# A change to a kernel

A Trainium2 kernel in raw Bass. Each change is traced through the code before it is run; then its result is given, and at the end why.

## The kernel

This version passes the check below. Parts that the changes do not touch are left out, as marked.

~~~python
from contextlib import ExitStack
import concourse.bass as bass
from concourse import mybir
ALU = mybir.AluOpType
ACT = mybir.ActivationFunctionType
F32 = mybir.dt.float32
I32 = mybir.dt.int32
U32 = mybir.dt.uint32
F16 = mybir.dt.float16
BF16 = mybir.dt.bfloat16
AX = mybir.AxisListType.X
P = 128
U = 4
Q = 16
EPS = 1e-5
def hold(eng, sem, value, alone=False):
    if isinstance(value, int):
        if value > 0:
            eng.wait_ge(sem, value)
        return
    eng.wait_ge(sem, value)
    if alone:
        eng.nop(nofuse=True)
def pool_hold(pool, sem, value):
    hold(pool, sem, value, alone=True)
# ... lines 26 to 60 left out
def gnn(nc, x, src, dst, edge_attr, W1f, b1f, W2f, b2f, W1b, b1b, W2b, b2b, W1n, b1n, W2n, b2n, out):
# ... lines 62 to 65 left out
    CE = P * U
    NCH = -(-E // CE)
    NCH += NCH % 2
    TILES = NCH * U
# ... lines 70 to 72 left out
    WB = 4
    WIN = WB * P
    GB = 16
    SLACK = 12
    BIG = float(1 << 20)
    CW = 2
    WC = 8
    REACH = 11
    CTILES = NCH * CW
    RING = NCH // 2
    BITS = 16
# ... lines 84 to 101 left out
    NBLK = NT // P
    NG = NBLK // GB
    WORDS = NBLK // BITS
    assert NBLK % BITS == 0 and WORDS == NCH // 2 and U * WORDS <= 512
# ... lines 106 to 116 left out
    with ExitStack() as ctx:
# ... lines 118 to 122 left out
        bank = [ctx.enter_context(nc.psum_tensor(f"bank{i}", [P, 512], F32)) for i in range(8)]
        ident = sb("ident", [P, P])
        before = sb("before", [P, U, P])
# ... lines 126 to 147 left out
        node_sums = sb("node_sums", [P, NBLK + WC, D])
        base_row = sb("base_row", [P, TILES], I32)
        hot_at = sb("hot_at", [P, NCH, U])
        steps = sb("steps", [P, WIN], F16)
# ... lines 152 to 165 left out
        def last_group(t, buf, store):
            full, rest = divmod(N - (NG - 1) * GB * P, P)
            at = (NG - 1) * GB * P
            whole = t[at:at + full * P, :].rearrange("(b p) d -> p b d", p=P)
            pairs = [(buf[:, 0:full, :], whole), (buf[0:rest, full:full + 1, :], t[at + full * P:N, :].unsqueeze(1))]
# ... lines 171 to 175 left out
        def front():
            with ExitStack() as lctx:
# ... lines 178 to 183 left out
                def carve(shape, dt=F32, size=4):
                    n = shape[1] * (shape[2] if len(shape) == 3 else 1)
                    words = -(-n * size // 32) * 8
                    t = scratch[:, taken[0]:taken[0] + words]
                    taken[0] += words
                    assert taken[0] <= (NBLK + WC - SCRATCH) * D
                    t = (t if dt == F32 else t.bitcast(dt))[0:shape[0], 0:n]
                    return t.rearrange("p (a b) -> p a b", a=shape[1]) if len(shape) == 3 else t
                nat = [carve([NCH, CE], I32), carve([NCH, CE], I32)]
                nat_f = [carve([NCH, CE]), carve([NCH, CE])]
                near, near_f = carve([NCH, WH], I32), carve([NCH, WH])
                run_a, run_b, spot, behind = (carve([NCH, WH]) for _ in range(4))
                spare0, spare1 = carve([NCH, WH]), carve([NCH, WH])
                nat_words = taken[0]
                lane_i, lane_nat = carve([NCH, CE], I32), carve([NCH, CE], F16, 2)
                base_nat, base_ok = carve([NCH, U], I32), carve([NCH, U], I32)
                due, base_near, base_off = (carve([NCH, U]) for _ in range(3))
                col_f, row_part, place, lane = (carve([P, NCH, U]) for _ in range(4))
                rel, is_pad, window, wrel, pw, deg, first_of, words, found, slot, rel_chunk = (
                    carve([P, TILES]) for _ in range(11))
                totals = carve([P, NCH, U])
                part2, part3, part4 = (carve([P, NCH]) for _ in range(3))
                rel_i, blk_i, bit_i, found_i, act_i = (carve([P, TILES], I32) for _ in range(5))
                act16 = carve([P, TILES], BF16, 2)
                blocks, groups, digit_i = (carve([P, NCH, U], I32) for _ in range(3))
                place_nat, slot_nat = carve([NCH, CE], F16, 2), carve([NCH, CE], F16, 2)
                order_bad, order_any = carve([NCH, 3]), carve([NCH, 1])
                top, bads, bad = carve([P, 3]), carve([P, 3]), carve([P, 1])
# ... lines 212 to 222 stand in the diff
                neg_lane_no2 = carve([P, 1])
                taken[0] = 0
                chosen = [carve([P, U, WORDS]) for _ in range(2)]
                vals = carve([P, TILES, V], BF16, 2)
                pick = [carve([P, U, CW * P], BF16, 2) for _ in range(2)]
                packed = carve([P, CTILES, V])
                assert taken[0] <= nat_words
                ring = [tmp(f"ring{q}", [P, U, D]) for q in range(RING)]
                into = tmp("into", [P, TILES, WB])
                into_c = tmp("into_c", [P, CTILES, WC])
                lane_at, lane_c_at = tmp("lane_at", [P, TILES]), tmp("lane_c_at", [P, CTILES])
                base_c_row = tmp("base_c_row", [1, CTILES], I32)
                lane_no, one = tmp("lane_no", [P, P]), tmp("one", [P, 1])
                eps16 = tmp("eps16", [P, 1])
                off = tmp("off", [P, U, P])
                lanes, spread = pair("lanes", [P, U, P]), pair("spread", [P, U * WB * D])
                late = [tmp(f"late{q}", [P, CW, D]) for q in range(LATE)]
# ... lines 240 to 245 left out
                    return handle
                (consts_ready, loaded, drawn, ids_in, pads_in, pad_written, emptied, halo_in, turned, ids_out, base_in,
                 ich, counted, nat_ready, runs_ready, bad_ready, place_ready, get_ready) = (fsem(n) for n in (
# ... lines 249 to 258 stand in the diff
                kept = [fsem(f"kept{q}") for q in range(GATHERS)]
                rows_in = [fsem(f"rows_in{h}") for h in range(2)]
                gathered = [fsem(f"gathered{q}") for q in range(GATHERS)]
                stored = [fsem(f"stored{j}") for j in range(STORES)]
# ... lines 263 to 275 left out
                def tiles_of(k):
                    return CW if k else U
# ... lines 278 to 282 left out
                def added_by(k, chunks):
                    return sum(tiles_of(j) * NCH for j in range(k)) + tiles_of(k) * chunks
                def early(c):
# ... lines 286 to 291 stand in the diff
                        def numbers(out, pattern, base=0, mult=0):
                            return nc.gpsimd.iota(out, pattern, base=base, channel_multiplier=mult,
                                                  allow_small_or_imprecise_dtypes=True)
# ... lines 295 to 302 left out
                        numbers(spot, [[1, WH]])
                        numbers(behind, [[-1, WH]], WH)
                        numbers(trash[:, :], [[0, 1]], N, 1)
                        numbers(half[:, :], [[0, U // 2], [1, 2]])
# ... lines 307 to 312 stand in the diff
                        nc.gpsimd.affine_select(out=lower, in_=lower, compare_op=ALU.is_gt, fill=0.0,
                                                base=0, pattern=[[1, P]], channel_multiplier=-1).then_inc(consts_ready, 1)
                        nc.gpsimd.affine_select(out=before[:, :, :], in_=before[:, :, :], compare_op=ALU.is_gt, fill=0.0,
# ... lines 316 to 330 left out
                        for n in range(NCH, 3 * NCH):
# ... lines 332 to 340 left out
                            for j in range(CW):
                                pool.indirect_dma_start(
                                    row[:, j, :], None, means[k - 1],
                                    bass.IndirectOffsetOnAxis(get_c[:, CW * c + j:CW * c + j + 1].bitcast(U32), 0)
                                ).then_inc(gathered[c % GATHERS], 16)
                    @block.vector
                    def _(dve):
# ... lines 348 to 362 left out
                        v.memset(one[:, :], 1.0)
# ... lines 364 to 372 left out
                        step(v.tensor_scalar(base_nat.unsqueeze(2), firsts, 7, None, ALU.arith_shift_right))
# ... lines 374 to 411 left out
                        step(v.tensor_tensor(out=run_b[:, 0:CE], in0=near_f[:, main], in1=near_f[:, 2 * HALO:], op=ALU.is_equal))
# ... lines 413 to 419 left out
                        def rows_of(out, ids):
                            assert P == 128 and GB == 16
                            at = tuple(slice(0, m) for m in out.shape)
                            lo7, lo11, part = (t[at] for t in (blocks, groups, row_part))
# ... lines 424 to 445 left out
                        v.tensor_scalar(lane_at[:, :], flat(lane), -2.0, None, ALU.mult)
                        step(v.scalar_tensor_tensor(out=hot, in0=is_pad, scalar=-BIG, in1=rel, op0=ALU.mult, op1=ALU.add))
                        v.tensor_scalar(place, hot_at[:, :, :], -1.0, float(WIN), ALU.max, ALU.min).then_inc(place_ready, 1)
# ... lines 449 to 451 left out
                        step(v.scalar_tensor_tensor(out=pw, in0=is_pad, scalar=0.0, in1=act_i.bitcast(F32),
                                                    op0=ALU.is_equal, op1=ALU.mult))
# ... lines 454 to 456 left out
                        for m in range(3):
                            ins = v.scalar_tensor_tensor(out=marks[:, :, m], in0=wrel, scalar=float(m), in1=pw,
                                                         op0=ALU.is_equal, op1=ALU.mult)
                        step(ins)
                        dve.wait_ge(turned, 4)
                        for u in range(U):
# ... lines 463 to 471 stand in the diff
                                                    op0=ALU.mult, op1=ALU.add))
                        step(v.reciprocal(share, deg))
                        for m in range(WB):
                            ins = v.scalar_tensor_tensor(out=into[:, :, m], in0=window, scalar=float(m), in1=share,
                                                         op0=ALU.is_equal, op1=ALU.mult)
# ... lines 477 to 480 left out
                        step(v.tensor_scalar(words, found_i, 0.0, None, ALU.add))
                        rows_of(get_row[:, :, :], get[SRC][:, :, :])
                        rows_of(put_row[:, :, :], col[SRC][:, :, :])
                        step(v.tensor_scalar(trash_i, trash[:, :].unsqueeze(2), 0.0, None, ALU.add))
                        rows_of(trash_row[:, :].unsqueeze(2), trash_i)
                        dve.wait_ge(marked, NCH)
                        step(v.tensor_copy(table_i, bank[7][:, 1:1 + WORDS]))
                        v.tensor_scalar(hi_i, table_i, 8, None, ALU.arith_shift_right)
                        step(v.tensor_scalar(lo_i, table_i, 255, None, ALU.bitwise_and))
                        v.tensor_scalar(table16[0], lo_i, 0.0, None, ALU.add)
                        v.tensor_scalar(table16[1], hi_i, 256.0, None, ALU.mult).then_inc(table_ready, 1)
# ... lines 492 to 502 left out
                        step(v.tensor_tensor(out=by_chunk(rel_chunk), in0=bases,
                                             in1=bases[:, :, 0:1].broadcast_to([P, NCH, U]), op=ALU.subtract))
                        step(v.tensor_tensor(out=vals[:, :, 4], in0=rel_chunk, in1=window, op=ALU.add))
                        step(v.scalar_tensor_tensor(out=vals[:, :, 5], in0=is_pad, scalar=0.0, in1=deg,
# ... lines 507 to 513 stand in the diff
                                    in1=bank[2 + h][:, u * WORDS:(u + 1) * WORDS], op0=ALU.is_equal, op1=ALU.mult,
                                    accum_out=found[:, c * U + u:c * U + u + 1])
                            ins.then_inc(chosen_ready, 1)
                        dve.wait_ge(chosen_ready, NCH)
                        step(v.tensor_scalar(found_i, found, 0.0, None, ALU.add))
                        step(v.tensor_tensor(out=found_i, in0=found_i, in1=bit_i, op=ALU.arith_shift_right))
                        step(v.tensor_scalar(act_i, found_i, 1, None, ALU.bitwise_and))
                        v.tensor_scalar(act16, act_i, 0.0, None, ALU.add).then_inc(act_ready, 1)
                        v.tensor_scalar(inactive[:, :], act_i, -1.0, 1.0, ALU.mult, ALU.add)
                        dve.wait_ge(ranked, 1)
# ... lines 524 to 536 left out
                        for c in range(NCH):
                            h = c % 2
                            hold(dve, packed_ready, c - 1)
                            for u in range(U):
                                ins = v.tensor_scalar(pick[h][:, u, :], steps[:, 0:CW * P],
                                                      slot[:, c * U + u:c * U + u + 1], None, ALU.is_equal)
# ... lines 543 to 552 left out
                        v.tensor_tensor(out=base_c_row[:, :].rearrange("p (c j) -> p c j", j=CW),
                                        in0=rel_row.rearrange("p (c j) -> p c j", j=CW),
                                        in1=bases[0:1, :, 0:1].broadcast_to([1, NCH, CW]), op=ALU.add
                                        ).then_inc(rel_row_ready, 1)
                        v.tensor_scalar(lane_c_at[:, :], packed[:, :, 3], -2.0, None, ALU.mult)
# ... lines 558 to 567 left out
                        for m in range(WC):
                            ins = v.scalar_tensor_tensor(out=into_c[:, :, m], in0=win_c, scalar=float(m), in1=share_c,
                                                         op0=ALU.is_equal, op1=ALU.mult)
# ... lines 571 to 573 left out
                        for i, over_it in enumerate((WIN, CW * P + 1, WC)):
# ... lines 575 to 578 left out
                        v.tensor_scalar(flag[:, :], bank[3][0:1, 0:1], 0.0, None, ALU.is_equal).then_inc(list_ready, 1)
                        def products(n):
# ... lines 581 to 584 left out
                                v.tensor_tensor(out=late[c % LATE][:, :, :], in0=late[c % LATE][:, :, :], in1=early(c),
                                                op=ALU.subtract).then_inc(diff_ready, 1)
                                dve.wait_ge(diff_ready, c + 1)
# ... lines 588 to 593 stand in the diff
                                            op=ALU.mult).then_inc(spread_ready, 1)
                        def adds(n):
                            k, c = divmod(n, NCH)
                            t, w, row = (CW, WC, base_c_row) if k else (U, WB, base_row)
# ... lines 598 to 608 left out
                        def wide(t):
                            return t.unsqueeze(2).broadcast_to([P, GB, D])
# ... lines 611 to 653 left out
                    def _(pe):
# ... lines 655 to 667 left out
                        pe.wait_ge(place_ready, 1)
                        for u in range(U):
                            ins = nc.tensor.transpose(bank[U + u][0:NCH, 0:P], place[:, :, u], ident[:, :])
                        ins.then_inc(turned, 1)
# ... lines 672 to 692 stand in the diff
                        nc.tensor.matmul(bank[4][:, 0:TILES], lower, act16, start=True, stop=True)
                        nc.tensor.matmul(bank[5][:, 0:TILES], ones16, act16, start=True, stop=True).then_inc(ranked, 1)
                        pe.wait_ge(slot_ready, 1)
# ... lines 696 to 698 left out
                        for c in range(NCH):
                            pe.wait_ge(pick_ready, c + 1)
                            for j in range(CW):
                                b, t = divmod(c * CW + j, PACK)
# ... lines 703 to 714 left out
                        for n in range(3 * NCH):
                            h, k = n % 2, n // NCH
                            t, w = (CW, WC * D) if k else (U, WB * D)
# ... lines 718 to 720 left out
                            for u in range(t):
                                ins = nc.tensor.matmul(bank[h][:, u * w:(u + 1) * w], lanes[h][:, u, :],
# ... lines 723 to 725 left out
                    def _(sp):
                        whole = (NCH - 1) * CE
                        for k, ids in ((SRC, src), (DST, dst)):
                            sp.dma_start(nat[k][0:NCH - 1, :], ids[0:whole].rearrange("(c e) -> c e", e=CE)
                                         ).then_inc(ids_in, 16)
                            sp.dma_start(nat[k][NCH - 1:NCH, 0:E - whole], ids[whole:E].unsqueeze(0)).then_inc(ids_in, 16)
# ... lines 732 to 747 left out
                        sp.dma_start(base_row[:, :], base_dram.unsqueeze(0).broadcast_to([P, TILES])
# ... lines 749 to 752 left out
                        def keep(n):
                            q = n % GATHERS
                            sp.wait_ge(*landed(n))
                            hold(sp, kept[q], 16 * (n // GATHERS))
                            sp.dma_start(rows0[:, n, :], ring[n % RING][:, :, :].rearrange("p u d -> p (u d)")
# ... lines 758 to 764 stand in the diff
                        sp.dma_start(place_dram, place_nat).then_inc(ids_out, 16)
                        while saved < RING:
                            keep(saved)
# ... lines 768 to 806 left out
                    def _(act):
                        act.wait_ge(emptied, 6)
                        for dst_t, src_t in (
# ... lines 810 to 813 left out
                            (b1e[0:H, :], b1f.unsqueeze(1)), (b1e[H:, :], b1b.unsqueeze(1)),
                            (b1nn[0:H, :], b1n.unsqueeze(1)), (b1nn[H:, :], b1n.unsqueeze(1)),
                            (b2e[:, 0:D], b2f.unsqueeze(0)), (b2e[:, D:], b2b.unsqueeze(0)),
                            (b2nn[:, :, :], b2n.unsqueeze(0).unsqueeze(0).broadcast_to([P, Q, D])),
                        ):
# ... lines 819 to 834 stand in the diff
                        done = 0
# ... lines 836 to 846 stand in the diff
                            nc.scalar.activation(lanes[h][:, 0:t, :], off[:, 0:t, :], ACT.Relu, bias=one[:, 0:1],
                                                 scale=-1.0).then_inc(lanes_ready, 1)
                        def square(g):
                            act.wait_ge(z_ready, g + 1)
                            nc.scalar.activation(sq[:, :, :], z[:, :, :], ACT.Square).then_inc(sq_ready, 1)
                        def root(g):
                            act.wait_ge(var_ready, g + 1)
                            nc.scalar.activation(rs[:, :], var[:, :], ACT.Sqrt, bias=eps16[:, 0:1],
                                                 scale=1.0 / D).then_inc(rs_ready, 1)
# ... lines 856 to 879 left out
        def clear_first():
            first_zeroed = sem("first_zeroed")
            with nc.Block() as block:
                @block.sync
                def _(sp):
                    sp.dma_start(table[0].rearrange("(p r) d -> p (r d)", p=P).rearrange("p (a b) -> p a b", b=ZW),
                                 zeros[:, :].unsqueeze(1).broadcast_to([P, 2 * W0 * NT // P // ZW, ZW])
# ... lines 887 to 889 left out
        def same_id(rows, k, c):
            return dict(in0=rows.rearrange("p (u j) -> p u j", u=U),
                        in1=get_col(k, c).broadcast_to([P, U, P]), op=ALU.is_equal)
        def get_col(k, c):
            return col[k][:, bass.ds(c, 1), :].rearrange("p a u -> p (a u)").unsqueeze(2)
        def layer(k):
# ... lines 896 to 903 left out
            with ExitStack() as lctx:
# ... lines 905 to 918 left out
                rows_in, gathered, scattered = lsem("rows_in", 2), lsem("gathered", 2), lsem("scattered", 2)
# ... lines 920 to 923 left out
                with nc.Block() as block:
                    @block.sync
                    def _(sp):
# ... lines 927 to 929 left out
                        def body(c, h, j):
                            hold(sp, same_ready, c - 1)
                            sp.dma_start(rows[h][:, :], row_of[DST][bass.ds(c, 1), :].broadcast_to([P, CE])
                                         ).then_inc(rows_in[h], 16)
# ... lines 934 to 940 left out
                    def _(dve):
# ... lines 942 to 948 left out
                        def body(c, h, j):
# ... lines 950 to 955 left out
                            hold(dve, rows_in[h], 16 * (j + 1))
# ... lines 957 to 973 left out
                            else:
# ... lines 975 to 980 left out
                                if k == 1:
                                    chain.step(nc.vector.tensor_tensor(
                                        out=cnt[:, :].unsqueeze(2), in0=g[:, :, D:D + 1], in1=g[:, :, o + D:o + D + 1],
# ... lines 984 to 990 left out
                                nc.vector.tensor_tensor(out=vals[h][:, :, :], in0=vals[h][:, :, :],
                                                        in1=r.unsqueeze(2).broadcast_to([P, U, D]),
# ... lines 993 to 1069 left out
        def nodes_y():
            with ExitStack() as lctx:
# ... lines 1072 to 1083 left out
                with nc.Block() as block:
# ... lines 1085 to 1101 left out
                    def _(dve):
                        chain = Chain(dve, ych, 10)
                        v = nc.vector
                        def body(c, h, j, parts):
                            chain.body(c)
                            s = slice(0, parts)
                            def wide(t):
                                return t.unsqueeze(2).broadcast_to([parts, Q, D])
                            hold(dve, nodes_in[h], 64 * (j + 1))
                            t = ta[h][s, :, :]
                            chain.step(v.tensor_tensor(out=q1[h][s, :].unsqueeze(2), in0=t[:, :, D:W0],
# ... lines 1113 to 1135 left out
                    def _(act):
                        def body(c, h, j, parts):
                            s = slice(0, parts)
                            hold(act, z_ready, c + 1)
                            nc.scalar.activation(sq[h][s, :, :], z[h][s, :, :], ACT.Square).then_inc(sq_ready, 1)
                            hold(act, var_ready, c + 1)
                            nc.scalar.activation(rs[h][s, :], var[h][s, :], ACT.Sqrt, bias=eps[s, 0:1],
                                                 scale=1.0 / D).then_inc(rs_ready, 1)
# ... lines 1144 to 1149 left out
        def edges_general():
            with ExitStack() as lctx:
# ... lines 1152 to 1160 left out
                rows_in, attrs_in, gathered = ([sem(f"{n}{h}") for h in range(2)] for n in ("e_rows_in", "e_attrs_in", "e_gathered"))
# ... lines 1162 to 1169 left out
                with nc.Block() as block:
                    @block.sync
                    def _(sp):
                        def body(c, h, j):
                            hold(sp, same_ready, c - 1)
                            for k in (SRC, DST):
                                sp.dma_start(rows[k][h][:, :], row_of[k][bass.ds(c, 1), :].broadcast_to([P, CE])
                                             ).then_inc(rows_in[h], 16)
                            hold(sp, turned, c - 1)
                            if isinstance(c, int) and c == NCH - 1:
                                sp.dma_start(feat[h][:, 0:TAILT, 2 * D:], attr_tail).then_inc(attrs_in[h], 16)
                                sp.dma_start(feat[h][0:TAILP, TAILT:TAILT + 1, 2 * D:], edge_attr[E - TAILP:E, :]
                                             .unsqueeze(1)).then_inc(attrs_in[h], 16)
# ... lines 1183 to 1187 left out
                    def _(pool):
                        def body(s, h, j, gather=True, scatter=True):
# ... lines 1190 to 1195 left out
                            for u in range(U):
                                for k, at in ((DST, 0), (SRC, D)):
                                    if gather:
                                        pool.indirect_dma_start(
                                            feat[h][:, u, at:at + D], None, y_table,
                                            bass.IndirectOffsetOnAxis(ix_get[k][h][:, u:u + 1].bitcast(U32), 0)
                                        ).then_inc(gathered[h], 16)
                                for k, at in ((DST, 0), (SRC, D)):
                                    if scatter:
                                        pool_hold(pool, scattered[k], 16 * (U * (s - 2) + u))
                                        pool.indirect_dma_start(
                                            flow_rows, bass.IndirectOffsetOnAxis(ix_put[k][h][:, u:u + 1].bitcast(U32), 0),
                                            sums[h][:, u, at:at + D], None, compute_op=ALU.add).then_inc(scattered[k], 16)
# ... lines 1209 to 1220 left out
                    def _(dve):
# ... lines 1222 to 1228 left out
                        def body(c, h, j):
# ... lines 1230 to 1235 left out
                            hold(dve, rows_in[h], 32 * (j + 1))
# ... lines 1237 to 1260 left out
                    def _(pe):
                        def body(c, h, j):
# ... lines 1263 to 1282 left out
                            for u in range(U):
                                for k, at in ((DST, 0), (SRC, D)):
                                    ins = nc.tensor.matmul(bank[6 + h][:, u * 2 * D + at:u * 2 * D + at + D],
                                                           same[k][h][:, u, :], flow[h][:, u, at:at + D],
# ... lines 1287 to 1290 left out
                    def _(act):
                        def body(c, h, j):
# ... lines 1293 to 1297 left out
                            nc.scalar.activation(hid[h][:, :], bank[2 + h][:, :], ACT.Relu, bias=b1e[:, 0:1]
# ... lines 1299 to 1305 left out
        def set_window(hot, c, u):
            return nc.vector.tensor_scalar(hot[:, u, :], steps[:, :], hot_at[:, bass.ds(c, 1), u:u + 1].squeeze(1),
                                           None, ALU.is_equal)
        def sum_windows(hot, parts, banks, w):
            for u in range(U):
                for m in range(WB):
                    at = ((u % 2) * WB + m) * W0
                    for i, part in enumerate(parts):
                        ins = nc.tensor.matmul(banks[u // 2][:, at:at + w], hot[:, u, m * P:(m + 1) * P],
                                               part[:, u, 0:w], start=(i == 0), stop=(i == len(parts) - 1))
            return ins
        def add_window(added, banks, base, u, w):
            t = node_sums[:, bass.ds(base, WB), 0:w]
            at = (u % 2) * WB * W0
            nc.vector.tensor_tensor(
                out=t, in0=t, in1=banks[u // 2][:, at:at + WB * W0].rearrange("p (m w) -> p m w", w=W0)[:, :, 0:w],
                op=ALU.add).then_inc(added, 1)
        def edges_fast():
            with ExitStack() as lctx:
# ... lines 1325 to 1330 left out
                at, y_win, pick = pair("at", [P, CE], F16), pair("y_win", [P, U, WB, D]), pair("pick", [P, WB, CE], BF16)
# ... lines 1332 to 1339 left out
                y_src = [buf(f"y_src{q}", [P, CW, D]) for q in range(AHEAD)]
                slot_at, unpack = pair("slot_at", [P, CE], F16), pair("unpack", [P, CW, CE], BF16)
                s_rest, s_parts = buf("s_rest", [P, CW, D]), [buf(f"s_part{i}", [P, CW, D], BF16) for i in range(3)]
                slot_of = buf("slot_of", [P, CW])
# ... lines 1344 to 1352 left out
                rows_in, attrs_in, scattered, at_in, y_in = (
                    [sem(f"h_{n}{h}") for h in range(2)]
                    for n in ("rows_in", "attrs_in", "scattered", "at_in", "y_in"))
# ... lines 1356 to 1377 left out
                with nc.Block() as block:
                    @block.sync
                    def _(sp):
                        def body(c, h, j, q, r):
# ... lines 1382 to 1385 left out
                            sp.dma_start(at[h][:, :], place_dram[bass.ds(c, 1), :].broadcast_to([P, CE])
# ... lines 1387 to 1393 left out
                            sp.dma_start(slot_at[h][:, :], slot_dram[bass.ds(c, 1), :].broadcast_to([P, CE])
                                         ).then_inc(slot_in[h], 16)
                            hold(sp, turned, c - 1, alone=True)
                            if known(c, lambda c: c == NCH - 1):
                                sp.dma_start(feat[h][:, 0:TAILT, 2 * D:], attr_tail).then_inc(attrs_in[h], 16)
                                sp.dma_start(feat[h][0:TAILP, TAILT:TAILT + 1, 2 * D:], edge_attr[E - TAILP:E, :]
                                             .unsqueeze(1)).then_inc(attrs_in[h], 16)
# ... lines 1401 to 1404 left out
                            sp.dma_start(rows[h][:, :], row_of[SRC][bass.ds(c, 1), :].broadcast_to([P, CE])
                                         ).then_inc(rows_in[h], 16)
                        edges_over(sp, body)
                    @block.gpsimd
                    def _(pool):
                        for n in range(NCH + AHEAD):
                            m = n - AHEAD
                            if n < NCH:
                                hold(pool, s_rest_ready, n - AHEAD + 1)
                                for j in range(CW):
                                    pool.indirect_dma_start(
                                        y_src[n % AHEAD][:, j, :], None, means[2],
                                        bass.IndirectOffsetOnAxis(get_c[:, CW * n + j:CW * n + j + 1].bitcast(U32), 0)
# ... lines 1418 to 1431 left out
                    def _(dve):
# ... lines 1433 to 1437 left out
                        for j in range(CW):
# ... lines 1439 to 1443 left out
                        def all_tiles(t):
                            return t.unsqueeze(1).broadcast_to([1, U, 2 * D])
# ... lines 1446 to 1452 left out
                        for h in range(2):
                            v.memset(mid_[h][:, :, 2 * D:], 0.0)
                            setup.step(v.memset(lo[h][:, :, 2 * D:], 0.0))
                            setup.step(v.tensor_scalar(hi[h][:, :, 2 * D:], weight[:, :].unsqueeze(1).broadcast_to(
                                [P, U, 1]), 0.0, None, ALU.add))
                        setup.step(v.tensor_scalar(twice[:, :], weight[:, :], 2.0, None, ALU.mult))
                        def unpack_hots(c, h, j):
                            hold(dve, slot_in[h], 16 * (j + 1))
                            hold(dve, turned, c - 1)
                            for a in range(CW):
                                ins = v.tensor_scalar(unpack[h][:, a, :], slot_at[h][:, :], slot_of[:, a:a + 1], None,
                                                      ALU.is_equal)
# ... lines 1465 to 1474 left out
                        def over_row(t):
                            return t[:, :].unsqueeze(2).broadcast_to([P, U, D])
# ... lines 1477 to 1555 left out
                        def same_ids(c, h, j):
                            hold(dve, rows_in[h], 16 * (j + 1))
                            halves = [P, 2, 2, 2 * P]
                            v.tensor_tensor(
# ... lines 1560 to 1562 left out
                                op=ALU.is_equal).then_inc(same_ready, 1)
# ... lines 1564 to 1670 left out
                    def _(act):
                        def split(c, h):
                            hold(act, flow_mm, c + 1)
                            hold(act, windowed, c - 1)
                            nc.scalar.activation(hi[h][:, :, 0:2 * D], flow_bank[:, 0:U * 2 * D].rearrange(
                                "p (u w) -> p u w", u=U), ACT.Relu).then_inc(hi_ready, 1)
# ... lines 1677 to 1699 left out
                        def square0(c):
                            hold(act, z0_ready, c + 1)
                            nc.scalar.activation(sq0[:, :, :], z0[:, :, :], ACT.Square).then_inc(sq0_ready, 1)
# ... lines 1703 to 1753 left out
        def nodes_out(fast):
            n = "s" if fast else "n"
            tail_parts = P if fast else TAILN
            with ExitStack() as lctx:
# ... lines 1758 to 1782 left out
                with nc.Block() as block:
# ... lines 1784 to 1859 left out
                    def _(act):
                        def strip(t, parts):
                            return t.rearrange("p (m n) -> p m n", m=4)[:, :, 0:parts]
                        def root(c, h, parts):
                            s = slice(0, parts)
                            hold(act, var_ready, c + 1)
                            nc.scalar.activation(rs[h][s, :], var[h][s, :], ACT.Sqrt, bias=eps[s, 0:1],
                                                 scale=1.0 / D).then_inc(rs_ready, 1)
                        def square(c, h, parts):
# ... lines 1869 to 1871 left out
                            nc.scalar.activation(sq[h][s, :, :], z[h][s, :, :], ACT.Square).then_inc(sq_ready, 1)
# ... lines 1873 to 1885 left out
                        def body(c, h, j, parts):
# ... lines 1887 to 1892 left out
                            for g in range(2):
                                hold(act, hid_mm, 2 * c + g + 1)
                                nc.scalar.activation(strip(hid[h][:, g * HC:(g + 1) * HC], parts),
                                                     strip(bank[2 + g][:, :], parts), ACT.Relu,
                                                     bias=b1nn[:, 0:1]).then_inc(hid_ready, 1)
# ... lines 1898 to 1993 left out
~~~

## The check

Each version is built for the chip and then run in the instruction-level simulator with its race detector on. The run must end, and the outputs must be finite and agree with the reference within bounds. A version can fail by a data race, a semaphore race, a deadlock, NaN or inf, wrong values, a read of memory that it has not written, or a refusal by the build. The simulator fills memory that was never written with NaN and refuses most reads of bytes that still belong to an earlier tile.

## Change 1, to the kernel above

~~~diff
--- before.py
+++ after.py
@@ -212,11 +212,13 @@
                 ones_col, trash_i = carve([P, 1]), carve([P, 1, 1], I32)
                 words_due, word_no = carve([P, NCH, U]), carve([P, WORDS])
                 marks = carve([P, TILES, 3], BF16, 2)
-                dst_hot = [carve([P, U, P], BF16, 2) for _ in range(2)]
+                HOTS = 4
+                dst_hot = [carve([P, U, P], BF16, 2) for _ in range(HOTS)]
                 table_i, hi_i, lo_i = (carve([P, WORDS], I32) for _ in range(3))
                 table16 = [carve([P, WORDS], BF16, 2) for _ in range(2)]
                 src_rows = [carve([P, 2, CE], F16, 2) for _ in range(2)]
-                off_lane, src_hot = [carve([P, CE], BF16, 2) for _ in range(2)], [carve([P, CE], BF16, 2) for _ in range(2)]
+                off_lane, src_hot = [carve([P, CE], BF16, 2) for _ in range(2)], [carve([P, CE], BF16, 2) for _ in range(HOTS)]
+                lane_p = carve([P, 1])
                 lower, ones16, zeros16 = carve([P, P], BF16, 2), carve([P, P], BF16, 2), carve([P, P], BF16, 2)
                 win_c, has_c, deg_c, share_c = (carve([P, CTILES]) for _ in range(4))
                 rel_row = carve([1, CTILES])
@@ -249,10 +251,11 @@
                      "consts_ready", "loaded", "drawn", "ids_in", "pads_in", "pad_written", "emptied", "halo_in",
                      "turned", "ids_out", "base_in", "ids_chain", "counted", "nat_ready", "runs_ready", "bad_ready",
                      "place_ready", "get_ready"))
-                (dst_hot_ready, marked, table_ready, off_ready, src_hot_ready, looked, chosen_ready, act_ready, ranked,
+                (dst_hot_ready, dst_hot_too, dst_off, marked, table_ready, off_ready, src_hot_ready, src_hot_too, looked, chosen_ready, act_ready, ranked,
                  vals_ready, pick_ready, packed_ready, rel_row_ready, rel_spread, list_ready, lanes_off) = (
                      fsem(n) for n in (
-                         "dst_hot_ready", "marked", "table_ready", "off_ready", "src_hot_ready", "looked",
+                         "dst_hot_ready", "dst_hot_too", "dst_off", "marked", "table_ready", "off_ready",
+                         "src_hot_ready", "src_hot_too", "looked",
                          "chosen_ready", "act_ready", "ranked", "vals_ready", "pick_ready", "packed_ready",
                          "rel_row_ready", "rel_spread", "list_ready", "lanes_off"))
                 slot_ready = fsem("slot_ready")
@@ -286,6 +289,12 @@
                     return ring[c // 2][:, CW * (c % 2):CW * (c % 2) + CW, :]
                 def by_chunk(t):
                     return t.rearrange("p (c u) -> p c u", u=U)
+                def shared(c):
+                    return c % 4 == 3
+                def shared_under(c):
+                    return max(c, 0) // 4
+                def alone_under(c):
+                    return max(c, 0) - shared_under(c)
                 with nc.Block() as block:
                     @block.gpsimd
                     def _(pool):
@@ -307,6 +316,7 @@
                         numbers(steps[:, :], [[1, WIN]])
                         numbers(lane_no[:, :], [[1, P]])
                         numbers(neg_lane_no2, [[0, 1]], 0, -2)
+                        numbers(lane_p, [[0, 1]], 0, 1)
                         numbers(word_no, [[1, WORDS]])
                         numbers(words_due, [[1, NCH // 2], [0, 2], [0, U]], -1)
                         numbers(due, [[BPT, U]], 0, BPT * U).then_inc(consts_ready, 1)
@@ -463,9 +473,10 @@
                             ins = v.tensor_copy(place_nat[:, u * P:(u + 1) * P], bank[U + u][0:NCH, 0:P])
                         ins.then_inc(place_ready, 1)
                         for c in range(NCH):
-                            h = c % 2
-                            hold(dve, marked, c - 1)
-                            v.tensor_tensor(out=dst_hot[h], in0=lane_no[:, :].unsqueeze(1).broadcast_to([P, U, P]),
+                            if shared(c):
+                                continue
+                            hold(dve, marked, c - HOTS + 1)
+                            v.tensor_tensor(out=dst_hot[c % HOTS], in0=lane_no[:, :].unsqueeze(1).broadcast_to([P, U, P]),
                                             in1=lane[:, c, :].unsqueeze(2).broadcast_to([P, U, P]), op=ALU.is_equal
                                             ).then_inc(dst_hot_ready, 1)
                         step(v.scalar_tensor_tensor(out=window, in0=is_pad, scalar=-BIG, in1=window,
@@ -507,7 +518,13 @@
                                                     op0=ALU.is_equal, op1=ALU.mult))
                         for c in range(NCH):
                             h = c % 2
+                            if shared(c + 1):
+                                dve.wait_ge(rows_in[(c + 1) // 2 % 2], 16 * ((c + 1) // 4 + 1))
+                                hold(dve, looked, c + 2 - HOTS)
+                                v.tensor_scalar(src_hot[(c + 1) % HOTS], src_rows[(c + 1) // 2 % 2][:, (c + 1) % 2, :],
+                                                lane_p, None, ALU.is_equal).then_inc(src_hot_too, 1)
                             dve.wait_ge(looked, c + 1)
+                            hold(dve, chosen_ready, c - 1)
                             for u in range(U):
                                 ins = v.scalar_tensor_tensor(
                                     out=chosen[h][:, u, :], in0=word_no, scalar=words[:, c * U + u:c * U + u + 1],
@@ -588,6 +605,9 @@
                             rows = (ring[c % RING][:, :, :], early(c), late[c % LATE][:, :, :])[k]
                             t, w, weights = (CW, WC, into_c) if k else (U, WB, into)
                             hold(dve, summed, n - 1)
+                            if k == 0:
+                                v.tensor_scalar(lanes[h][:, U - 1, :], steps[:, 0:P], -2.0,
+                                                lane_at[:, c * U + U - 1:c * U + U], ALU.mult, ALU.is_equal)
                             v.tensor_tensor(out=spread[h][:, :].rearrange("p (t w d) -> p t w d", t=t, w=w),
                                             in0=rows.unsqueeze(2).broadcast_to([P, t, w, D]),
                                             in1=weights[:, c * t:(c + 1) * t, :].unsqueeze(3).broadcast_to([P, t, w, D]),
@@ -672,21 +692,27 @@
                         pe.wait_ge(dst_hot_ready, 1)
                         nc.tensor.matmul(bank[7][:, 0:WORDS + 2], zeros16, zeros16[:, 0:WORDS + 2], start=True, stop=False)
                         for c in range(NCH):
-                            pe.wait_ge(dst_hot_ready, c + 1)
+                            if shared(c):
+                                pe.wait_ge(dst_hot_too, shared_under(c) + 1)
+                            else:
+                                pe.wait_ge(dst_hot_ready, alone_under(c) + 1)
                             for u in range(U):
-                                ins = nc.tensor.matmul(bank[7][:, c // 2:c // 2 + 3], dst_hot[c % 2][:, u, :],
+                                ins = nc.tensor.matmul(bank[7][:, c // 2:c // 2 + 3], dst_hot[c % HOTS][:, u, :],
                                                        marks[:, c * U + u, :], start=False,
                                                        stop=(c == NCH - 1 and u == U - 1))
                             ins.then_inc(marked, 1)
                         pe.wait_ge(table_ready, 1)
                         for c in range(NCH):
                             h = c % 2
-                            pe.wait_ge(src_hot_ready, c + 1)
+                            if shared(c):
+                                pe.wait_ge(src_hot_too, shared_under(c) + 1)
+                            else:
+                                pe.wait_ge(src_hot_ready, alone_under(c) + 1)
                             hold(pe, chosen_ready, c - 1)
                             for u in range(U):
                                 for i in range(2):
                                     ins = nc.tensor.matmul(bank[2 + h][:, u * WORDS:(u + 1) * WORDS],
-                                                           src_hot[h][:, u * P:(u + 1) * P], table16[i],
+                                                           src_hot[c % HOTS][:, u * P:(u + 1) * P], table16[i],
                                                            start=(i == 0), stop=(i == 1))
                             ins.then_inc(looked, 1)
                         pe.wait_ge(act_ready, 1)
@@ -758,7 +784,8 @@
                                          ).then_inc(kept[q], 16)
                         saved = 0
                         for i in range(NCH // 2):
-                            hold(sp, off_ready, 2 * i - 2)
+                            hold(sp, off_ready, alone_under(2 * i - 2))
+                            hold(sp, src_hot_too, shared_under(2 * i - 2))
                             sp.dma_start(src_rows[i % 2], lane_dram[2 * i:2 * i + 2, :].unsqueeze(0).broadcast_to(
                                 [P, 2, CE])).then_inc(rows_in[i % 2], 16)
                         sp.wait_ge(place_ready, 2)
@@ -819,16 +846,32 @@
                             act.dma_start(dst_t, src_t).then_inc(loaded, 16)
                         act.wait_ge(loaded, 19 * 16)
                         act.wait_ge(consts_ready, 3)
+                        act.wait_ge(place_ready, 1)
                         for c in range(NCH):
-                            h = c % 2
+                            if not shared(c):
+                                continue
+                            hold(act, dst_hot_too, shared_under(c))
+                            for u in range(U):
+                                ins = nc.scalar.activation(off[:, u, :], lane_no[:, :], ACT.Square,
+                                                           bias=lane_at[:, c * U + u:c * U + u + 1], scale=2.0)
+                            ins.then_inc(dst_off, 1)
+                            act.wait_ge(dst_off, shared_under(c) + 1)
+                            hold(act, marked, c - HOTS + 1)
+                            nc.scalar.activation(dst_hot[c % HOTS], off[:, :, :], ACT.Relu, bias=one[:, 0:1],
+                                                 scale=-1.0).then_inc(dst_hot_too, 1)
+                        k = 0
+                        for c in range(NCH):
+                            if shared(c):
+                                continue
                             act.wait_ge(rows_in[c // 2 % 2], 16 * (c // 4 + 1))
-                            hold(act, src_hot_ready, c - 1)
-                            nc.scalar.activation(off_lane[h], src_rows[c // 2 % 2][:, c % 2, :], ACT.Square,
+                            hold(act, src_hot_ready, k - 1)
+                            nc.scalar.activation(off_lane[k % 2], src_rows[c // 2 % 2][:, c % 2, :], ACT.Square,
                                                  bias=neg_lane_no2, scale=2.0).then_inc(off_ready, 1)
-                            act.wait_ge(off_ready, c + 1)
-                            hold(act, looked, c - 1)
-                            nc.scalar.activation(src_hot[h], off_lane[h], ACT.Relu, bias=one[:, 0:1], scale=-1.0
+                            act.wait_ge(off_ready, k + 1)
+                            hold(act, looked, c - HOTS + 1)
+                            nc.scalar.activation(src_hot[c % HOTS], off_lane[k % 2], ACT.Relu, bias=one[:, 0:1], scale=-1.0
                                                  ).then_inc(src_hot_ready, 1)
+                            k += 1
                         act.wait_ge(list_ready, 1)
                         act.wait_ge(packed_ready, NCH)
                         act.wait_ge(ids_out, 64)
@@ -836,11 +879,11 @@
                         def lane_hots(n):
                             k, c = divmod(n, NCH)
                             h = n % 2
-                            t, at = (CW, lane_c_at) if k else (U, lane_at)
+                            w, t, at = (CW, CW, lane_c_at) if k else (U, U - 1, lane_at)
                             hold(act, lanes_ready, n)
                             for u in range(t):
                                 ins = nc.scalar.activation(off[:, u, :], lane_no[:, :], ACT.Square,
-                                                           bias=at[:, c * t + u:c * t + u + 1], scale=2.0)
+                                                           bias=at[:, c * w + u:c * w + u + 1], scale=2.0)
                             ins.then_inc(lanes_off, 1)
                             act.wait_ge(lanes_off, n + 1)
                             hold(act, summed, n - 1)
~~~

### Trace

1. Hunks in order.
 - Carve: `dst_hot` and `src_hot` go from 2 to `HOTS = 4` buffers; `lane_p` [P, 1] is new.
 - Semaphores: `dst_hot_too`, `dst_off` and `src_hot_too` are new.
 - Helpers: `shared`, `shared_under`, `alone_under`.
 - Pool: an iota fills `lane_p`.
 - DVE destination loop: skips shared chunks, slot `c % HOTS`, wait on `marked`.
 - DVE chosen loop: builds `src_hot` for shared `c + 1`; adds a hold on `chosen_ready`.
 - DVE products: for k == 0 writes `lanes[h][:, U - 1, :]`.
 - PE: selects the semaphore by chunk, slots `c % HOTS`.
 - SP: the `src_rows` loop holds on two semaphores.
 - ACT: new loop for shared `dst_hot` through `off`; source loop skips shared chunks with its own counter `k`; `lane_hots` makes U - 1 hots in round 0.

2. The counting helpers. Shared chunks are 3, 7, 11 and so on. `shared_under(c) = max(c, 0) // 4` gives 0 at c=3, 1 at c=4, 1 at c=7, 2 at c=8: the shared chunks below c. `alone_under` gives 3 at c=3, 3 at c=4, 6 at c=8. For c=-2 both give 0. The counts are exact.

3. Can DVE overwrite a `dst_hot` slot that PE still reads? Slot c % 4 was last used by chunk c - 4, finished when `marked` is c - 3; the hold is `c - HOTS + 1`, which is c - 3. At c=4 it waits for 1, at c=8 for 5. ACT holds the same value for c=7: 4, which covers chunk 3. PE waits `alone_under(c) + 1` or `shared_under(c) + 1`: c=2 takes 3, c=3 takes 1 of `dst_hot_too`, c=4 takes 4. Each matches its producer's increment.

4. ACT inputs in the new loop. It reads `lane_no` (Pool; `consts_ready` 3 is awaited), `lane_at` and `one`. Is `lane_at` written by then? DVE writes `lane_at`, then a `step(...)`, then the clamp into `place` that increments `place_ready`. ACT waits `place_ready` 1, so `lane_at` is complete, and the `one` memset stands earlier still. In `off`, Square gives (2·lane_no − 2·lane)², and Relu of 1 minus that is 1 only on equality, the same one-hot that DVE makes.

5. Reuse of `off`. Before writing, ACT holds `dst_hot_too` at `shared_under(c)`, so the previous Relu has read it; Relu waits `dst_off` at `shared_under(c) + 1`. The first `lane_hots` comes after `list_ready`, which follows the table, `marked` and so all `dst_hot_too`. That closes the later reuse of `off`.

6. Does the destination phase lock? ACT at c=3 needs only `place_ready` 1 and no `marked`; at c=7 it needs `marked` 4, which PE reaches from DVE's chunks 0 to 2 and ACT's chunk 3. DVE at c=8 needs `marked` 5, reachable likewise. No cycle.

7. Source rows. SP at i loads chunks 2i and 2i+1 into slot i % 2, previously holding 2i-4 and 2i-3. At i=3 the holds are `off_ready` alone_under(4) = 3 and `src_hot_too` 1: chunks 0, 1, 2 and 3, all slot-1 readers included. At i=4: 5 and 1, which covers chunks 4 and 5. At i=2: 2 and 0. Both readers of each slot are covered. DVE for chunk 3 waits `rows_in[1]` at 16, for chunk 7 at 32; chunk 7 is load i=3, the second on slot 1. The next load on that slot cannot start until the wait has passed and the read is done, so no other DMA's increments can meet the wait.

8. ACT source loop. `off_lane[k % 2]` was read by Relu k - 2, finished at `src_hot_ready` k - 1, which is the hold. `src_hot[c % 4]` holds `looked` c - 3. For c=4, k=3: `off_ready` 4, `looked` 1. PE for c=4 waits `src_hot_ready` alone_under(4)+1 = 4. Consistent.

9. DVE chosen loop. At c=2 it builds chunk 3 with no `looked` wait; at c=6, chunk 7 with `looked` 4, which covers chunk 3. PE at chunk 3 needs `src_hot_too` 1, issued at c=2 before DVE waits for `looked` 3. Does SP now stall something DVE needs first? SP's loop now depends on DVE reaching c=2 from i=3 on. The `base_row` DMA is issued before that loop, and `place_dram` and `keep` after it. DVE before the chosen loop has the `table_ready` work and left-out lines; no printed wait there names a later SP transfer. At the end, the last `c + 1` reaches NCH, where NCH is even; if NCH % 4 is 0, chunk NCH - 1 is built at c = NCH - 2. If `shared(NCH)` were true NCH % 4 would be 3, which an even NCH excludes.

10. `chosen` aliasing. The added hold `chosen_ready` c - 1 orders the rewrite of `chosen[h]` and only names DVE's own earlier increments, already issued. `lane_p` is carved after the `nat` words, so the overlay from `taken[0] = 0` (asserted under `nat_words`) does not reach it. Its iota precedes the last `consts_ready` increment of that group, as do `neg_lane_no2` and `steps`.

11. Lanes in round 0. Scalars: −2·steps compared with `lane_at` = −2·lane; equality is exact on small integers. `steps[:, 0:P]` holds 0..127. Shapes [P, P] agree; an immediate and one [P, 1] fp32 pointer are legal by the Trainium skill's VectorE page on scalar operands. The write follows `hold(dve, summed, n - 1)`, so PE has finished with `lanes[h]` from n - 2, and the next instruction increments `spread_ready`. ACT writes only columns 0..2, bias index `c * 4 + u`. In rounds 1 and 2, w = t = CW, as before. PE's waits at this point are left out; the matmul needs `spread`, so `spread_ready` gates it.

12. Space. Growth is four [P, 512] BF16 buffers, 4096 bytes, plus 32 for `lane_p`, in the carve bounded by `(NBLK + WC - SCRATCH) * D`. `SCRATCH`, D and N are not printed, so the total cannot be formed. The buffers are inside `node_sums`, so SBUF itself does not grow.

13. Weighing. Every slot, count and wait traced closes. The riskiest new access is DVE's read of `src_rows` beside SP's reload; `hold(sp, src_hot_too, shared_under(2 * i - 2))` closes it. The remaining doubt is the carve assertion and the left-out waits. The forecast is a pass.

Verdict before the run: it passes the check (chance of passing: 83 in 100).

### Result

The version passed the check. It also gave the right result on a Trainium2 chip.

## Why change 1 passed

A near version failed with a data race:

~~~text
RaceCondition: Single-core race (core 0)
WRITE(node_sums) without proper synchronization with prior op WRITE(node_sums) which is DVE instruction #204, but this WRITE is only synchronized with DVE instructions through #203.
[cut]
~~~

From that version to this one:

~~~diff
--- before.py
+++ after.py
@@ -225,5 +225,5 @@
                 neg_lane_no2 = carve([P, 1])
                 taken[0] = 0
-                chosen = carve([P, U, WORDS])
+                chosen = [carve([P, U, WORDS]) for _ in range(2)]
                 vals = carve([P, TILES, V], BF16, 2)
                 pick = [carve([P, U, CW * P], BF16, 2) for _ in range(2)]
@@ -525,7 +525,8 @@
                                                 lane_p, None, ALU.is_equal).then_inc(src_hot_too, 1)
                             dve.wait_ge(looked, c + 1)
+                            hold(dve, chosen_ready, c - 1)
                             for u in range(U):
                                 ins = v.scalar_tensor_tensor(
-                                    out=chosen[:, u, :], in0=word_no, scalar=words[:, c * U + u:c * U + u + 1],
+                                    out=chosen[h][:, u, :], in0=word_no, scalar=words[:, c * U + u:c * U + u + 1],
                                     in1=bank[2 + h][:, u * WORDS:(u + 1) * WORDS], op0=ALU.is_equal, op1=ALU.mult,
                                     accum_out=found[:, c * U + u:c * U + u + 1])
~~~

Why it holds: `chosen` is scratch, rewritten for each chunk by DVE with nothing reading it; only `found` is used. Two writes to the same bytes still need an order. `chosen[h]` alternates, so chunk c collides only with chunk c - 2. `hold(dve, chosen_ready, c - 1)` means chunks 0 to c - 2 have finished. PE's `hold(pe, chosen_ready, c - 1)` before `looked` reaches c + 1 gives the same bound indirectly, so the new hold repeats it. The starting kernel has two `chosen` buffers and PE's hold but no such DVE hold, and it passes; removing only that hold from this version was not run.

In the near version `out=chosen[:, u, :]` is one buffer. Chunk c then collides with chunk c - 1, while `dve.wait_ge(looked, c + 1)` proves only chunks up to c - 2. The message fits: a WRITE(`node_sums`), the tensor that the carve assertion bounds, against DVE #204, synchronized only through #203. Likely #204 is chunk 0's first write and the racing write chunk 1's; the message does not name the pair.

The rule, from the message with the code: DVE program order alone is not accepted as ordering two overlapping writes. The Trainium skill's VectorE page says the pipeline flush does not make a same-engine read-after-write safe; for write-after-write it gives no such measurement.

The trace in hindsight. The forecast was right. Step 10 reached the line that the near version lacks, `hold(dve, chosen_ready, c - 1)`, and says it orders the rewrite of `chosen[h]`. It gave no chunk distance: two buffers put the collision at c - 2, which the hold covers, and one buffer puts it at c - 1, which it does not. Step 13 instead named the `src_rows` reload as riskiest; its counts recount correctly (i=3: 3 and 1; i=4: 5 and 1). Steps 9 and 11 rested partly on left-out lines, and step 12 on unprinted sizes. The passing build settles the carve assertion, and the passing run settles the feared stall for these inputs.

To carry over. When a loop of VectorE instructions rewrites a scratch output that nobody reads, count how many chunks back the same bytes were written and check that a semaphore wait, direct or through another engine, or an explicit drain proves that chunk finished.
